# A change to a kernel

A Trainium2 kernel in raw Bass. Each change is traced through the code before it is run; then its result is given, and at the end why.

## The inputs

From the reference program:

~~~python
kernel_name = 'mk_gnn_resnorm_d2_gnn_r8_756aa2'
~~~

The reference program's inputs, by name, type and shape:

~~~text
x: float32 [12500, 256]
src: int32 [212500]
dst: int32 [212500]
edge_attr_4: float32 [212500, 4]
edge_attr_8: float32 [212500, 8]
node_vec1: float32 [12500, 1]
L0_gnn_sc_w0: float32 [64, 64]
L0_gnn_sc_w1: float32 [64, 64]
L0_gnn_lin1_w0: float32 [64, 64]
L0_gnn_lin1_w1: float32 [64, 64]
L0_gnn_fc_w1: float32 [8, 64]
L0_gnn_fc_w2: float32 [64, 256]
L0_gnn_lin2_w00: float32 [64, 64]
L0_gnn_lin2_w01: float32 [64, 64]
L0_gnn_lin2_w10: float32 [64, 64]
L0_gnn_lin2_w11: float32 [64, 64]
L1_gnn_lin_w: float32 [256, 256]
L1_gnn_att: float32 [8, 64]
L1_gnn_ln_w: float32 [256]
L1_gnn_ln_b: float32 [256]
~~~

## The kernel

This version passes the check below. Parts that the changes do not touch are left out, as marked.

~~~python
import math
from contextlib import ExitStack
import concourse.bass as bass
from concourse import mybir
from concourse.alu_op_type import AluOpType as ALU
F32 = mybir.dt.float32
I32 = mybir.dt.int32
ACT = mybir.ActivationFunctionType
AX = mybir.AxisListType.X
P = 128
NODES = 12500
EDGES = 212500
FEAT = 256
MUL = 64
SCALARS = 8
HEADS = 8
HEAD_DIM = FEAT // HEADS
BATCH = 7
BATCHES = 2 * math.ceil(NODES / P / BATCH / 2)
NODE_TILES = BATCHES * BATCH
NODES_PAD = NODE_TILES * P
TILES = 14
HALF = TILES // 2
# ... lines 24 to 26 left out
PER_ROW = EDGES_PAD // P
WINDOW = 128
TABLE = NODES_PAD + WINDOW
ROUNDS = math.ceil(NODES_PAD / WINDOW)
ROUND_BLOCK = 14
# ... lines 32 to 37 stand in the diff
GROUP_SUBS = 4
SUB_TILES = GROUP_SUBS * RUN
SUB_GROUPS = math.ceil(EDGES / (GROUP_SUBS * SUB))
SUBS = SUB_GROUPS * GROUP_SUBS
SUM_WIDE = 10 * MUL
# ... lines 43 to 48 left out
NEG_SLOPE = 0.2
C_S = math.sin(math.pi / 8.0)
C_X = math.cos(math.pi / 8.0)
CONV_SCALE = C_X / math.sqrt(20.0) / math.sqrt(2 * MUL)
SELF_SCALE = C_S / math.sqrt(MUL)
# ... lines 54 to 59 stand in the diff
def in_turns(eng, steps, turn, body, peeled=1):
# ... lines 61 to 66 stand in the diff
def is_pair(i, n):
    return type(i) is int and i == n
def wait_alone(eng, sem, value):
    eng.wait_ge(sem, value)
    eng.nop(nofuse=True)
class Phase:
# ... lines 73 to 77 left out
    def __exit__(self, *e):
        if e[0] is None:
            self.clear()
        return self.stack.__exit__(*e)
    def sb(self, name, shape, dt=F32):
        return self.stack.enter_context(self.nc.sbuf_tensor(f"{self.name}_{name}", shape, dt))
    def ps(self, name, shape, dt=F32):
        return self.stack.enter_context(self.nc.psum_tensor(f"{self.name}_{name}", shape, dt))
    def sem(self, name):
        s = self.stack.enter_context(self.nc.semaphore(f"{self.name}_{name}"))
        self.sems.append(s)
        return s
# ... lines 90 to 94 left out
def constants(nc, io, c):
    with Phase(nc, "const") as ph:
        loaded, ramped, zeroed, made = ph.sem("loaded"), ph.sem("ramped"), ph.sem("zeroed"), ph.sem("made")
        ones = ph.sb("ones", [P, P])
        with nc.Block() as block:
            @block.sync
            def _(sp):
                sp.dma_start(c["factor"][:], io["node_factor"]).then_inc(loaded, 16)
                for name in ("first_dst", "last_dst", "sub_first", "sub_last"):
# ... lines 104 to 115 left out
            def _(dve):
# ... lines 117 to 120 left out
                nc.vector.memset(c["sub_first"][:, 0:1], 0).then_inc(made, 1)
                dve.wait_ge(made, 4)
                for to, last, first in (("reach", "last_dst", "first_dst"), ("sub_reach", "sub_last", "sub_first")):
                    nc.vector.tensor_tensor(c[to][:], c[last][:], c[first][:], ALU.subtract).then_inc(made, 1)
                for to, of in (("step", "first_dst"), ("sub_step", "sub_first")):
                    nc.vector.tensor_tensor(c[to][:], c[of][:, 1:], c[of][:, 0:-1], ALU.subtract).then_inc(made, 1)
                nc.vector.tensor_copy(c["sub_start_f"][:], c["sub_first"][:]).then_inc(made, 1)
# ... lines 128 to 147 left out
def project_sources(nc, io, c, y):
    with Phase(nc, "lin1") as ph:
# ... lines 150 to 158 left out
        with nc.Block() as block:
            @block.sync
            def _(sp):
                def load(s, b):
                    sp.dma_start(xt[:, b].rearrange("p c j n -> p c (j n)"),
                                 xt_dram[:, :, bass.ds(s * BATCH * P, BATCH * P)]).then_inc(x_in[b], 16)
# ... lines 165 to 270 left out
def convolve_edges(nc, io, c, y, sums):
    with Phase(nc, "conv") as ph:
        fc1 = ph.sb("fc1", [P, P])
        fc2 = ph.sb("fc2", [P, 2, 4 * MUL])
        es = ph.sb("es", [P, 2, HALF * P])
        ids = ph.sb("ids", [P, 2, 2 * TILES], I32)
        ea = ph.sb("ea", [P, 2, TILES * 4])
        ht = ph.sb("ht", [P, 2, HALF, P])
        xg = ph.sb("xg", [P, 2, TILES, FEAT])
# ... lines 280 to 285 left out
        agg_s = ph.sb("agg_s", [P, 2, 8 * MUL])
# ... lines 287 to 310 left out
        with Phase(nc, "conv_r") as rs:
            place = place_windows(nc, c, rs, psum_a[0])
            meta_in = [rs.sem(f"meta_in{b}") for b in range(2)]
            rows_in = [[rs.sem(f"rows_in{b}_{k}") for k in range(TILES)] for b in range(2)]
# ... lines 315 to 317 left out
            ad_done, mids_done, agg_done = rs.sem("ad_done"), rs.sem("mids_done"), rs.sem("agg_done")
            copied, added = rs.sem("agg_copied"), rs.sem("added")
            def one_round():
                place()
                with nc.Block() as block:
# ... lines 323 to 340 left out
                    def _(pool):
                        def add_sums(g, b, first):
# ... lines 343 to 345 left out
                            at = pool.value_load(c["start_i"][0:1, bass.ds(g, 1)], min_val=0, max_val=NODES_PAD)
# ... lines 347 to 366 left out
                        for b in range(2):
                            for k in range(TILES):
                                pool.wait_ge(rows_in[b][k], 16 * GROUPS // 2)
                    @block.tensor
                    def _(pe):
                        def hidden(g, b, i, first):
                            pe.wait_ge(meta_in[b], 48 * (i + 1))
# ... lines 374 to 380 left out
                        def weigh(g, b, k, t, first):
                            pe.wait_ge(silu_done, g + 1)
                            if not first:
                                pe.wait_ge(mids_done, t - BANKS + 1)
                            nc.tensor.matmul(psum_w[(TILES * b + k) % BANKS][:, 0:4].rearrange("p q f -> p (q f)"),
                                             ht[:, b, k % HALF], fc2[:, k // HALF], start=True, stop=True,
                                             skip_group_check=True).then_inc(w_done, 1)
                        def pair(i, first, last):
# ... lines 389 to 392 left out
                            for b in range(2):
                                g = 2 * i + b
                                last_g = last and b == 1
                                for k in range(TILES):
# ... lines 397 to 408 left out
                                    pe.wait_ge(mids_done, t + 1)
                                    pe.wait_ge(ad_done, t + 1)
                                    nc.tensor.matmul(psum_a[b][:], sel[:, b, k],
                                                     mids[:, k % HALF].rearrange("p q f -> p (q f)"),
                                                     start=(k == 0), stop=(k == TILES - 1)).then_inc(agg_done, 1)
                        in_pairs(pe, GROUPS, pair)
                    @block.scalar
                    def _(act):
                        def silu(g, b, first):
                            act.wait_ge(h_done, g + 1)
                            if not first:
                                act.wait_ge(w_done, TILES * (g - 1))
                            flat = ht[:, b].rearrange("f k p -> f (k p)")
                            half = HALF * P // 2
                            for q in range(2):
                                a = nc.scalar.activation(flat[:, q * half:(q + 1) * half], psum_h[q][:, 0:half],
                                                         ACT.Silu, scale=1.0 / math.sqrt(SCALARS))
                            a.then_inc(silu_done, 1)
                        def copy_out(g, b, first):
                            act.wait_ge(agg_done, TILES * (g + 1))
                            if not first:
                                act.wait_ge(added, 16 * (g - 1))
                            nc.scalar.activation(agg_s[:, b], psum_a[b][:], ACT.Copy).then_inc(copied, 1)
                        def pair(i, first, last):
                            if first:
                                silu(0, 0, True)
                            for b in range(2):
                                g = 2 * i + b
                                for k in range(TILES):
# ... lines 438 to 443 left out
                                    nc.scalar.activation(mids[:, s, 0:4], raw[:, s, 0:4], ACT.Copy,
                                                         scale=ea[:, b, 4 * k:4 * k + 1]).then_inc(ad_done, 1)
# ... lines 446 to 449 left out
                    def _(dve):
                        def select(g, b, i, half, first):
                            if half == 0:
                                dve.wait_ge(meta_in[b], 48 * (i + 1))
# ... lines 454 to 457 left out
                                if not first:
                                    dve.wait_ge(agg_done, TILES * (g - 1))
# ... lines 460 to 464 left out
                        def dot_products(g, b, i, half):
                            n = 2 * g + half
                            for k in range(half * HALF, (half + 1) * HALF):
                                dve.wait_ge(rows_in[b][k], 16 * (i + 1))
                            shape = [P, HALF, 3, MUL]
                            part = slice(half * HALF, (half + 1) * HALF)
                            e = ea[:, b].rearrange("p (k f) -> p k f", f=4)[:, part, 1:4]
                            nc.vector.tensor_tensor(
                                dots[:], xg[:, b, part, MUL:].rearrange("p k (c f) -> p k c f", c=3),
# ... lines 474 to 480 left out
                        def pair(i, first, last):
# ... lines 482 to 485 left out
                            for b in range(2):
                                g = 2 * i + b
                                last_g = last and b == 1
                                for k in range(TILES):
# ... lines 490 to 492 left out
                                    if not (first and b == 0 and k < HALF):
                                        dve.wait_ge(agg_done, t - HALF + 1)
                                    w = psum_w[(TILES * b + k) % BANKS]
                                    m, x = mids[:, s], xg[:, b, k].rearrange("p (c f) -> p c f", c=4)
# ... lines 497 to 505 left out
                                    nc.vector.tensor_tensor(
                                        m[:, 4:7], raw[:, s, 4:5].to_broadcast([P, 3, MUL]),
                                        ea[:, b, 4 * k + 1:4 * k + 4].unsqueeze(2).to_broadcast([P, 3, MUL]),
                                        ALU.mult).then_inc(mids_done, 1)
                                    if k == 4:
                                        dot_products(g, b, i, 1)
                                    if k in (6, 8) and not last_g:
                                        select(g + 1, 1 - b, i + b, (k - 6) // 2, first and b == 0)
                                    if k == 11 and not last_g:
                                        dot_products(g + 1, 1 - b, i + b, 0)
                        in_pairs(dve, GROUPS, pair)
# ... lines 517 to 523 stand in the diff
    DEPTH = 8
# ... lines 525 to 535 stand in the diff
        agg_s = ph.sb("agg_s", [P, GROUP_SUBS, 4 * MUL])
        row_no = ph.sb("row_no", [P, 1])
        hand = ph.sb("hand", [P, SUBS])
# ... lines 539 to 545 stand in the diff
        psum_a = [ph.ps(f"a{b}", [P, 512]) for b in range(2)]
        psum_own = ph.ps("dve", [P, 512])
        ramp = psum_own[:, 0:ROWS]
# ... lines 549 to 563 stand in the diff
                for m in range(4):
                    nc.gpsimd.iota(row_no[ROWS * m:ROWS * (m + 1)], [[0, 1]], base=0, channel_multiplier=1,
                                   allow_small_or_imprecise_dtypes=True).then_inc(numbered, 1)
            @block.vector
            def _(dve):
                nc.vector.memset(fc1[:], 0.0).then_inc(zeroed, 1)
                nc.vector.memset(es[:], 0.0).then_inc(zeroed, 1)
# ... lines 571 to 575 left out
                nc.vector.tensor_copy(ramp, c["ramp"][:, 0:ROWS]).then_inc(set_up, 1)
                dve.wait_ge(set_up, 3)
                for m in range(4):
                    nc.vector.memset(mask[ROWS * m:ROWS * (m + 1), m:m + 1], 1.0).then_inc(set_up, 1)
# ... lines 580 to 603 left out
            def _(sp):
# ... lines 605 to 613 left out
                sp.dma_start(sums[NODES:NODES_PAD + ROWS, :], zeros[0:NODES_PAD + ROWS - NODES, :])\
                    .then_inc(cleared, 16)
                sp.wait_ge(cleared, 16)
                sp.wait_ge(weights_in, 16 * 8)
        with nc.Block() as block:
            @block.sync
# ... lines 620 to 626 stand in the diff
                                 io["sub_attr"][bass.ds(g, 1)].rearrange("o p k -> (o p) k")).then_inc(meta_in[b], 16)
                    sp.dma_start(es[0:2 * SCALARS, b], io["sub_scalars_t"][:, bass.ds(g * PAIRS * P, PAIRS * P)])\
                        .then_inc(meta_in[b], 16)
# ... lines 630 to 674 stand in the diff
                    if q == 0:
                        pe.wait_ge(meta_in[b], 48 * (i + 1))
                    if not (first and q == 0):
                        pe.wait_ge(silu_done, 2 * g + q)
                    part = slice(q * HALF_PAIRS * P, (q + 1) * HALF_PAIRS * P)
                    nc.tensor.matmul(psum_h[:, 0:HALF_PAIRS * P], fc1[:], es[:, b, part], start=True,
                                     stop=True).then_inc(h_done, 1)
                def weigh(g, b, u, early):
                    n = PAIRS * g + u
                    if u % HALF_PAIRS == 0:
                        pe.wait_ge(silu_done, 2 * g + 1 + u // HALF_PAIRS)
                    if not early:
                        pe.wait_ge(mids_done, 2 * n - 2)
                    for h in range(2):
                        part = slice(h * MUL, (h + 1) * MUL)
                        mm = nc.tensor.matmul(psum_w[:, 2 * (u % 2) + h, 0:4 * MUL], ht[part, b % 2, u], fc2[part],
                                              start=True, stop=True, skip_group_check=True)
                    mm.then_inc(w_done, 1)
                def add_up(g, b, i, k):
                    s, j = k // RUN, k % RUN
                    t = SUB_TILES * g + k
                    a = psum_a[s % 2]
                    x = mids[:, (SUB_TILES * b + k) % DEPTH]
                    if j == 0 and not (not has(i, b, -1) and s < 2):
                        pe.wait_ge(copied, GROUP_SUBS * g + s - 1)
                    pe.wait_ge(sel_done, t + 1)
                    pe.wait_ge(mids_done, t + 1)
                    for m in range(4):
                        w, of = (4 * MUL, x[:, 0:4]) if m == 0 else (2 * MUL, x[:, 3 + m::4 - m])
                        mm = nc.tensor.matmul(a[ROWS * m:ROWS * (m + 1), 0:w].rearrange("p (q f) -> p q f", f=MUL),
                                              sel[:, b % 2, k, m], of, start=(j == 0), stop=False,
                                              skip_group_check=True)
                    mm.then_inc(agg_done, 1)
                def hand_on(g, b, i, s):
                    if s > 0 or has(i, b, -1):
                        if s == 0:
                            pe.wait_ge(hand_done, g + 1)
                        pe.wait_ge(copied, GROUP_SUBS * g + s)
                        for m in range(4):
                            w = 4 * MUL if m == 0 else 2 * MUL
                            mm = nc.tensor.matmul(psum_a[s % 2][ROWS * m:ROWS * m + 1, 0:w], hand_col[:, b, s, m:m + 1],
                                                  agg_s[:, (s - 1) % GROUP_SUBS, 0:w], start=False, stop=True,
                                                  skip_group_check=True)
                        mm.then_inc(summed, 1)
                    else:
                        pe.wait_ge(hand_done, 1)
                        pe.wait_ge(agg_done, RUN)
                        pe.nop().then_inc(summed, 1)
                def turn(i):
                    if type(i) is int and i == 0:
# ... lines 725 to 747 stand in the diff
                def silu(g, b, q, early):
                    act.wait_ge(h_done, 2 * g + q + 1)
                    if q == 0 and not early:
                        act.wait_ge(w_done, PAIRS * (g - 1))
                    nc.scalar.activation(ht[:, b % 2, q * HALF_PAIRS:(q + 1) * HALF_PAIRS].rearrange("f u p -> f (u p)"),
                                         psum_h[:, 0:HALF_PAIRS * P], ACT.Silu, scale=1.0 / math.sqrt(SCALARS))\
                        .then_inc(silu_done, 1)
                def copy_out(g, s, early):
# ... lines 756 to 774 stand in the diff
            def _(dve):
                def place(g, b, i):
                    dve.wait_ge(meta_in[b], 48 * (i + 1))
                    shape = [P, GROUP_SUBS, RUN]
                    nc.vector.tensor_tensor(
                        rel[:, b % 2].rearrange("p (s j) -> p s j", j=RUN), ids[:, b, 1].rearrange("p (s j) -> p s j", j=RUN),
                        start_b[:, bass.ds(GROUP_SUBS * g, GROUP_SUBS)].unsqueeze(2).to_broadcast(shape),
                        ALU.subtract).then_inc(rel_done, 1)
                    shape = [P, GROUP_SUBS, 4]
                    nc.vector.tensor_tensor(
                        hand_col[:, b], hand[:, bass.ds(GROUP_SUBS * g, GROUP_SUBS)].unsqueeze(2).to_broadcast(shape),
                        mask[:].unsqueeze(1).to_broadcast(shape), ALU.mult).then_inc(hand_done, 1)
                def select(g, b, k, early):
                    if k == 0:
                        dve.wait_ge(rel_done, g + 1)
                    if not early:
                        dve.wait_ge(agg_done, SUB_TILES * (g - 2) + k + 1)
                    shape = [P, 4, ROWS]
                    nc.vector.scalar_tensor_tensor(
                        out=sel[:, b % 2, k], in0=ramp.unsqueeze(1).to_broadcast(shape), scalar=rel[:, b % 2, k:k + 1],
                        in1=ea[:, b, k].unsqueeze(2).to_broadcast(shape), op0=ALU.is_equal,
                        op1=ALU.mult).then_inc(sel_done, 1)
                def products(g, b, i, u):
                    n, t, d = PAIRS * g + u, SUB_TILES * g + 2 * u, (SUB_TILES * b + 2 * u) % DEPTH
                    dve.wait_ge(w_done, n + 1)
                    if has(i, b, -1) or 2 * u >= DEPTH:
                        dve.wait_ge(agg_done, t + 2 - DEPTH)
                    for k in (2 * u, 2 * u + 1):
                        dve.wait_ge(rows_in[b][k], 16 * (i + 1))
                    w = psum_w[:, 2 * (u % 2):2 * (u % 2) + 2, 0:4 * MUL].rearrange("p h (q f) -> p h q f", f=MUL)
                    nc.vector.tensor_tensor(
                        mids[:, d:d + 2, 0::7], w[:, :, 0:2],
                        xg[:, b, 2 * u:2 * u + 2, 0:MUL].unsqueeze(2).to_broadcast([P, 2, 2, MUL]), ALU.mult)
                    shape = [P, 2, 3, MUL]
                    for h in range(2):
                        nc.vector.tensor_tensor(
                            mids[:, d + h, 1:7].rearrange("p (q c) f -> p q c f", q=2),
                            w[:, h, 2:4].unsqueeze(2).to_broadcast(shape),
                            xg[:, b, 2 * u + h, MUL:].rearrange("p (c f) -> p c f", c=3).unsqueeze(1)
                            .to_broadcast(shape), ALU.mult).then_inc(mids_done, 1)
                def turn(i):
                    if type(i) is int and i == 0:
# ... lines 817 to 828 stand in the diff
                            products(g, b, i, u)
                            if more:
                                for k in (2 * u, 2 * u + 1):
                                    select(g + 1, after, k, not has(i, b, -1))
                in_subs(dve, turn)
def end_convolution(nc, io, c, sums, x1, xpa, att, chunks):
    TURN = 2 * BATCH - 1
    PAIR = 2 * BATCH
    with Phase(nc, f"mid{chunks}") as ph:
# ... lines 838 to 840 left out
        lin2 = ph.sb("lin2", [P, 6, P])
# ... lines 842 to 847 left out
        rows = ph.sb("rows", [P, 2, BATCH, chunks, P])
        rows_t = ph.sb("rows_t", [P, 2, chunks, P])
# ... lines 850 to 858 left out
        buffers = 2 if chunks == 4 else 1
# ... lines 860 to 865 left out
        stored = [ph.sem(f"stored{b}") for b in range(2)]
# ... lines 867 to 873 left out
        with nc.Block() as block:
            @block.sync
            def _(sp):
# ... lines 877 to 883 left out
                third = (0, 1, w10) if chunks == 4 else (0, 0, w01)
                fourth = (1, 0, w10) if chunks == 4 else (1, 1, w10)
# ... lines 886 to 888 left out
                block_matrix(sp, w_in, lin2_raw[:, 3 if chunks == 4 else 2, :], [fourth])
                block_matrix(sp, w_in, lin2_raw[:, 4, :], [(1, 0, w01)])
                block_matrix(sp, w_in, lin2_raw[:, 5, :], [(0, 1, w10)])
                sp.dma_start(att[NODES_PAD:TABLE, :], att_zero[:]).then_inc(att_out, 16)
                with nc.allow_non_contiguous_dma(reason="columns of the attention's block matrix, once"):
                    for h in range(HEADS):
                        at = h * HEAD_DIM % P
# ... lines 896 to 901 left out
            def _(dve):
# ... lines 903 to 908 left out
                nc.vector.tensor_scalar(lin2[:], lin2_raw[:], CONV_SCALE, None, ALU.mult).then_inc(w_made, 1)
# ... lines 910 to 927 left out
        with nc.Block() as block:
            @block.sync
            def _(sp):
                def load(s, b):
                    sp.dma_start(rows[:, b].rearrange("p j q f -> p (j q f)"), batch_rows(sums, s))\
                        .then_inc(x_in[b], 16)
                    sp.dma_start(xt[:, b].rearrange("p c j n -> p c (j n)"),
                                 xt_dram[:, :, bass.ds(s * BATCH * P, BATCH * P)]).then_inc(x_in[b], 16)
                    sp.dma_start(xn[:, b].rearrange("p j f -> p (j f)"), batch_rows(io["x"], s)).then_inc(x_in[b], 16)
# ... lines 937 to 942 left out
                def pair(i, first, last):
                    if first:
                        load(0, 0)
                        load(1, 1)
                    for b in range(2):
                        s = 2 * i + b
                        if not last:
                            wait_alone(sp, pre_done, BATCH * (s + 1))
                            load(s + 2, b)
                        wait_alone(sp, out_done, BATCH * (s + 1))
                        sp.dma_start(batch_rows(x1, s), out[:, b].rearrange("p j f -> p (j f)")).then_inc(stored[b], 16)
# ... lines 954 to 958 left out
                for b in range(2):
                    sp.wait_ge(stored[b], 16 * BATCHES // 2)
                    sp.wait_ge(proj_stored[b], 32 * BATCHES // 2)
            @block.tensor
            def _(pe):
                def pair(i, first, last):
                    def step(t, n, exists):
                        if exists(0):
# ... lines 967 to 971 left out
                            for q in range(chunks):
                                mm = nc.tensor.transpose(psum_s[n % buffers][:, q], rows[:, b, j, q], c["ident"][:])
                            mm.then_inc(s_turned, 1)
                        if exists(1):
# ... lines 976 to 980 left out
                            z = psum_z[r]
                            if chunks == 4:
                                for q in (2, 3):
                                    nc.tensor.matmul(z[:, 0:FEAT], rows_t[:, r, q],
# ... lines 985 to 995 stand in the diff
                                mm = nc.tensor.matmul(z[:, h * P:(h + 1) * P], xt[:, b, h, j], w_self[:, h],
                                                      start=False, stop=True, skip_group_check=True)
                            mm.then_inc(z_done, 1)
                        if exists(TURN):
# ... lines 1000 to 1020 left out
            def _(act):
                def pair(i, first, last):
                    def step(t, n, exists):
                        if exists(0):
# ... lines 1025 to 1027 left out
                            nc.scalar.activation(rows_t[:, n % 2], psum_s[n % buffers][:, 0:chunks], ACT.Copy).then_inc(s_copied, 1)
# ... lines 1029 to 1052 left out
            def _(dve):
                def pair(i, first, last):
                    def step(t, n, exists):
# ... lines 1056 to 1076 left out
                        if n % BATCH == 4 and exists(BATCH + 4):
# ... lines 1078 to 1081 left out
                            if exists(BATCH + 4 + PAIR):
                                dve.wait_ge(stored[b], 16 * (i + (n - BATCH) // PAIR))
# ... lines 1084 to 1090 left out
def source_maxima(nc, io, c, att, scores):
    with Phase(nc, "maxima") as ph:
# ... lines 1093 to 1116 left out
        rows_in = [[ph.sem(f"rows_in{b}_{k}") for k in range(TILES)] for b in range(2)]
# ... lines 1118 to 1228 left out
def attend_edges(nc, io, c, xpa, att, scores, sums):
    with Phase(nc, "att") as ph:
        ids = ph.sb("ids", [P, 2, 2 * TILES], I32)
        sc = ph.sb("sc", [P, 2, TILES, 2, HEADS])
        ai = ph.sb("ai", [WINDOW, 2, HEADS])
        xg = ph.sb("xg", [P, 2, TILES, FEAT + HEADS])
        agg_s = ph.sb("agg_s", [P, 2, FEAT + HEADS])
# ... lines 1236 to 1244 left out
        meta_in = [ph.sem(f"meta_in{b}") for b in range(2)]
        rows_in = [[ph.sem(f"rows_in{b}_{k}") for k in range(TILES)] for b in range(2)]
# ... lines 1247 to 1249 left out
        msg_done, agg_done = ph.sem("msg_done"), ph.sem("agg_done")
        copied, added = ph.sem("agg_copied"), ph.sem("added")
        place = place_windows(nc, c, ph, psum_a[0])
        def one_round():
            place()
            with nc.Block() as block:
                @block.sync
                def _(sp):
                    def pair(i, first, last):
                        for b in range(2):
# ... lines 1260 to 1267 left out
                            at = sp.value_load(c["start_i"][0:1, bass.ds(g, 1)], min_val=0, max_val=NODES_PAD)
# ... lines 1269 to 1271 left out
                def _(pool):
                    def add_sums(g, b, first):
# ... lines 1274 to 1276 left out
                        at = pool.value_load(c["start_i"][0:1, bass.ds(g, 1)], min_val=0, max_val=NODES_PAD)
# ... lines 1278 to 1421 left out
def attend_in_order(nc, io, c, xpa, att, sums):
    LINE = TILES + 2
    WIDE = FEAT + HEADS
    QUARTS = math.ceil(TILES / 4)
    PARTS = ((0, 4), (4, 8), (8, 11), (11, 14))
    with Phase(nc, "ord") as ph:
        ids = ph.sb("ids", [P, TURN, 2 * TILES], I32)
        near = ph.sb("near", [P, TURN, 2, TILES], I32)
        ai = ph.sb("ai", [WINDOW, TURN, HEADS])
        xg = ph.sb("xg", [P, TURN, TILES, WIDE])
        agg_s = ph.sb("agg_s", [P, 2, WIDE])
# ... lines 1433 to 1438 left out
        hand_col = ph.sb("hand_col", [P, TURN])
# ... lines 1440 to 1465 left out
        meta_in = [ph.sem(f"meta_in{b}") for b in range(TURN)]
        rows_in = [[ph.sem(f"rows_in{b}_{k}") for k in range(TILES)] for b in range(TURN)]
# ... lines 1468 to 1478 left out
        msg_done, agg_done, summed = ph.sem("msg_done"), ph.sem("agg_done"), ph.sem("summed")
        copied, stored = ph.sem("agg_copied"), ph.sem("stored")
# ... lines 1481 to 1486 left out
        def has(i, b, d):
            return type(i) is not int or 0 <= TURN * i + b + d < ATT_GROUPS
# ... lines 1489 to 1521 left out
        with nc.Block() as block:
            @block.sync
            def _(sp):
                def load(g, b, first):
                    if not first:
                        wait_alone(sp, below_done, g - TURN + 1)
                    sp.dma_start(ids[:, b], io["ids"][bass.ds(g, 1)].rearrange("o p k -> (o p) k"))\
                        .then_inc(meta_in[b], 16)
                    sp.dma_start(near[:, b].rearrange("p d k -> p (d k)"),
                                 io["near"][bass.ds(g, 1)].rearrange("o p k -> (o p) k")).then_inc(meta_in[b], 16)
                    at = sp.value_load(c["start_i"][0:1, bass.ds(g, 1)], min_val=0, max_val=NODES_PAD)
                    sp.dma_start(ai[:, b], att[bass.ds(at, WINDOW), HEADS:2 * HEADS]).then_inc(meta_in[b], 16)
                def store(g, b, first):
                    wait_alone(sp, copied, g + 1)
                    if not first:
                        wait_alone(sp, stored, 16 * g)
                    at = sp.value_load(c["start_i"][0:1, bass.ds(g, 1)], min_val=0, max_val=NODES_PAD)
                    sp.dma_start(sums[bass.ds(at, WINDOW), :], agg_s[:, b % 2]).then_inc(stored, 16)
# ... lines 1540 to 1570 left out
            def _(pe):
# ... lines 1572 to 1605 left out
                def hand_on(g, b, second):
# ... lines 1607 to 1612 left out
                    nc.tensor.matmul(psum_hand[:, WIDE:WIDE + HEADS], c["ident"][:, P - 1:P],
                                     tops[:, (b - 1) % TURN, 1], start=True, stop=True,
                                     skip_group_check=True).then_inc(handed, 1)
                def add_up(g, b, i, k):
                    pe.wait_ge(msg_done, TILES * g + k + 1)
                    nc.tensor.matmul(psum_a[b % 2][:, 0:WIDE], sel[:, b, k], xg[:, b, k], start=(k == 0),
                                     stop=(k == TILES - 1 and not has(i, b, -1)),
                                     skip_group_check=True).then_inc(agg_done, 1)
                def turn(i):
# ... lines 1622 to 1628 left out
                    for b in range(TURN):
# ... lines 1630 to 1632 left out
                        more = has(i, b, 1)
                        after, after_i = (b + 1) % TURN, i + (b + 1) // TURN
# ... lines 1635 to 1649 left out
                        if has(i, b, -1):
                            pe.wait_ge(carry_done, g)
                            nc.tensor.matmul(psum_a[b % 2][:, 0:WIDE], first_row[:], carry[:], start=False, stop=True,
                                             skip_group_check=True).then_inc(summed, 1)
# ... lines 1654 to 1658 left out
            def _(act):
# ... lines 1660 to 1684 left out
                def turn(i):
# ... lines 1686 to 1690 left out
                    for b in range(TURN):
# ... lines 1692 to 1694 left out
                        more = has(i, b, 1)
# ... lines 1696 to 1802 left out
                def weigh(g, b, part):
                    if part == 0:
                        dve.wait_ge(prob_done, g + 1)
                    k0, k1 = PARTS[part]
                    x = xg[:, b, k0:k1, 0:FEAT].rearrange("p k (h d) -> p k h d", h=HEADS)
                    nc.vector.tensor_tensor(
                        x, x, prob[:, k0:k1].unsqueeze(3).to_broadcast([P, k1 - k0, HEADS, HEAD_DIM]),
                        ALU.mult).then_inc(msg_done, k1 - k0)
# ... lines 1811 to 1863 left out
        rows_in = [ph.sem(f"rows_in{b}") for b in range(2)]
        x_in = [ph.sem(f"x_in{b}") for b in range(2)]
        stored = [ph.sem(f"stored{b}") for b in range(2)]
# ... lines 1867 to 1877 left out
                def load(s, b):
                    sp.dma_start(rows[:, b].rearrange(flat), batch_rows(heads, s)).then_inc(rows_in[b], 16)
                    sp.dma_start(xn[:, b].rearrange(flat), batch_rows(x1, s)).then_inc(x_in[b], 16)
                def store(s, b):
                    wait_alone(sp, out_done, s + 1)
                    sp.dma_start(batch_rows(out_dram, s), res[:, b].rearrange(flat)).then_inc(stored[b], 16)
# ... lines 1884 to 1998 left out
    sums = scratch("sum_rows", [TABLE, 8 * MUL])
# ... lines 2000 to 2102 left out
~~~

## The check

Each version is built for the chip and then run in the instruction-level simulator with its race detector on. The run must end, and the outputs must be finite and agree with the reference within bounds. A version can fail by a data race, a semaphore race, a deadlock, NaN or inf, wrong values, a read of memory that it has not written, or a refusal by the build. The simulator fills memory that was never written with NaN and refuses most reads of bytes that still belong to an earlier tile.

## Change 1, to the kernel above

~~~diff
--- before.py
+++ after.py
@@ -32,6 +32,7 @@
 BANKS = 4
 AHEAD = 3
 TURN = 4
+SUB_TURN = 2
 RUN = 3
 SUB = RUN * P
 ROWS = 32
@@ -54,6 +55,7 @@
 def in_pairs(eng, steps, body, peeled=1):
     for i in range(peeled):
         body(i, i == 0, False)
+    eng.addr_align(256, max_nops=32)
     with eng.Fori(peeled, steps // 2 - 1) as i:
         body(i, False, False)
     body(steps // 2 - 1, False, True)
@@ -61,6 +63,7 @@
     last = math.ceil(steps / turn) - 1
     for i in range(peeled):
         body(i)
+    eng.addr_align(256, max_nops=32)
     with eng.Fori(peeled, last) as i:
         body(i)
     body(last)
@@ -517,7 +520,7 @@
                 rs.clear()
             rounds(nc, c, one_round)
 def in_subs(eng, body, peeled=1):
-    in_turns(eng, SUB_GROUPS, TURN, body, peeled)
+    in_turns(eng, SUB_GROUPS, SUB_TURN, body, peeled)
 def convolve_in_order(nc, io, c, y, sums):
     PAIRS = SUB_TILES // 2
     HALF_PAIRS = PAIRS // 2
@@ -525,11 +528,11 @@
     with Phase(nc, "sub") as ph:
         fc1 = ph.sb("fc1", [P, P])
         fc2 = ph.sb("fc2", [P, 4 * MUL])
-        es = ph.sb("es", [P, TURN, PAIRS * P])
-        ids = ph.sb("ids", [P, TURN, 2, SUB_TILES], I32)
-        ea = ph.sb("ea", [P, TURN, SUB_TILES, 4])
+        es = ph.sb("es", [P, SUB_TURN, PAIRS * P])
+        ids = ph.sb("ids", [P, SUB_TURN, 2, SUB_TILES], I32)
+        ea = ph.sb("ea", [P, SUB_TURN, SUB_TILES, 4])
         ht = ph.sb("ht", [P, 2, PAIRS, P])
-        xg = ph.sb("xg", [P, TURN, SUB_TILES, FEAT])
+        xg = ph.sb("xg", [P, SUB_TURN, SUB_TILES, FEAT])
         rel = ph.sb("rel", [P, 2, SUB_TILES])
         sel = ph.sb("sel", [P, 2, SUB_TILES, 4, ROWS])
         mids = ph.sb("mids", [P, DEPTH, 8, MUL])
@@ -539,7 +542,7 @@
         step_f = ph.sb("step_f", [P, SUBS])
         start_b = ph.sb("start_b", [P, SUBS])
         mask = ph.sb("mask", [P, 4])
-        hand_col = ph.sb("hand_col", [P, TURN, GROUP_SUBS, 4])
+        hand_col = ph.sb("hand_col", [P, SUB_TURN, GROUP_SUBS, 4])
         zeros = ph.sb("zeros", [P, SUM_WIDE])
         psum_h = ph.ps("h", [P, 512])
         psum_w = ph.ps("w", [P, 4, 512])
@@ -549,15 +552,15 @@
         zeroed, weights_in, scaled = ph.sem("zeroed"), ph.sem("weights_in"), ph.sem("scaled")
         numbered, spread, stepped, set_up = ph.sem("numbered"), ph.sem("spread"), ph.sem("stepped"), ph.sem("set_up")
         cleared = ph.sem("cleared")
-        meta_in = [ph.sem(f"meta_in{b}") for b in range(TURN)]
-        rows_in = [[ph.sem(f"rows_in{b}_{k}") for k in range(SUB_TILES)] for b in range(TURN)]
+        meta_in = [ph.sem(f"meta_in{b}") for b in range(SUB_TURN)]
+        rows_in = [[ph.sem(f"rows_in{b}_{k}") for k in range(SUB_TILES)] for b in range(SUB_TURN)]
         h_done, silu_done, w_done = ph.sem("h_done"), ph.sem("silu_done"), ph.sem("w_done")
         rel_done, sel_done, mids_done = ph.sem("rel_done"), ph.sem("sel_done"), ph.sem("mids_done")
         hand_done, agg_done, summed = ph.sem("hand_done"), ph.sem("agg_done"), ph.sem("summed")
         copied = ph.sem("agg_copied")
         stored = [ph.sem(f"stored{s}") for s in range(GROUP_SUBS)]
         def has(i, b, d):
-            return type(i) is not int or 0 <= TURN * i + b + d < SUB_GROUPS
+            return type(i) is not int or 0 <= SUB_TURN * i + b + d < SUB_GROUPS
         with nc.Block() as block:
             @block.gpsimd
             def _(pool):
@@ -620,7 +623,7 @@
             def _(sp):
                 def load(g, b, first):
                     if not first:
-                        wait_alone(sp, agg_done, SUB_TILES * (g - TURN + 1))
+                        wait_alone(sp, agg_done, SUB_TILES * (g - SUB_TURN + 1))
                     sp.dma_start(ids[:, b].rearrange("p d k -> p (d k)"),
                                  io["sub_ids"][bass.ds(g, 1)].rearrange("o p k -> (o p) k")).then_inc(meta_in[b], 16)
                     sp.dma_start(ea[:, b].rearrange("p k f -> p (k f)"),
@@ -630,45 +633,44 @@
                 def store(g, first):
                     for s in range(GROUP_SUBS):
                         n = GROUP_SUBS * g + s
+                        at = sp.value_load(c["sub_first"][0:1, bass.ds(n, 1)], min_val=0, max_val=NODES_PAD)
                         wait_alone(sp, copied, n + 1)
                         if not (first and s == 0):
-                            wait_alone(sp, stored[s - 1], 64 * (g + 1 if s > 0 else g))
-                        at = sp.value_load(c["sub_first"][0:1, bass.ds(n, 1)], min_val=0, max_val=NODES_PAD)
-                        for m in range(4):
-                            w, col = (4 * MUL, 0) if m == 0 else (2 * MUL, 2 * MUL * (m + 1))
-                            sp.dma_start(sums[bass.ds(at, ROWS), col:col + w],
-                                         agg_s[ROWS * m:ROWS * (m + 1), s, 0:w]).then_inc(stored[s], 16)
+                            wait_alone(sp, stored[s - 1], 32 * (g + 1 if s > 0 else g))
+                        sp.dma_start(sums[bass.ds(at, ROWS), 0:8 * MUL].rearrange("r (m f) -> m r f", m=4),
+                                     agg_s[:, s, 0:2 * MUL]).then_inc(stored[s], 16)
+                        sp.dma_start(sums[bass.ds(at, ROWS), 8 * MUL:], agg_s[0:ROWS, s, 2 * MUL:]).then_inc(stored[s], 16)
                 def turn(i):
-                    for b in range(TURN):
-                        g = TURN * i + b
+                    for b in range(SUB_TURN):
+                        g = SUB_TURN * i + b
                         if has(i, b, 0):
-                            load(g, b, not has(i, b, -TURN))
-                        if has(i, b, -TURN):
-                            store(g - TURN, not has(i, b, -TURN - 1))
+                            load(g, b, not has(i, b, -SUB_TURN))
+                        if has(i, b, -SUB_TURN):
+                            store(g - SUB_TURN, not has(i, b, -SUB_TURN - 1))
                     if type(i) is int and i > 1:
-                        for g in range(TURN * i, SUB_GROUPS):
+                        for g in range(SUB_TURN * i, SUB_GROUPS):
                             store(g, False)
                         for s in range(GROUP_SUBS):
-                            sp.wait_ge(stored[s], 64 * SUB_GROUPS)
+                            sp.wait_ge(stored[s], 32 * SUB_GROUPS)
                 in_subs(sp, turn, 2)
             @block.gpsimd
             def _(pool):
                 def turn(i):
-                    for b in range(TURN):
-                        g = TURN * i + b
+                    for b in range(SUB_TURN):
+                        g = SUB_TURN * i + b
                         if not has(i, b, 0):
                             break
                         wait_alone(pool, meta_in[b], 48 * (i + 1))
                         for k in range(SUB_TILES):
-                            if has(i, b, -TURN):
-                                wait_alone(pool, mids_done, SUB_TILES * (g - TURN) + k + 1)
+                            if has(i, b, -SUB_TURN):
+                                wait_alone(pool, mids_done, SUB_TILES * (g - SUB_TURN) + k + 1)
                             nc.gpsimd.indirect_dma_start(xg[:, b, k], None, y,
                                                          bass.IndirectOffsetOnAxis(ids[:, b, 0, k:k + 1], 0))\
                                 .then_inc(rows_in[b][k], 16)
                 in_subs(pool, turn)
-                for b in range(TURN):
+                for b in range(SUB_TURN):
                     for k in range(SUB_TILES):
-                        pool.wait_ge(rows_in[b][k], 16 * len(range(b, SUB_GROUPS, TURN)))
+                        pool.wait_ge(rows_in[b][k], 16 * len(range(b, SUB_GROUPS, SUB_TURN)))
             @block.tensor
             def _(pe):
                 def hidden(g, b, i, q, first):
@@ -725,23 +727,24 @@
                         hidden(0, 0, 0, 0, True)
                         hidden(0, 0, 0, 1, True)
                         weigh(0, 0, 0, True)
-                    for b in range(TURN):
-                        g = TURN * i + b
+                        weigh(0, 0, 1, True)
+                    for b in range(SUB_TURN):
+                        g = SUB_TURN * i + b
                         if not has(i, b, 0):
                             break
                         more = has(i, b, 1)
-                        after, after_i = (b + 1) % TURN, i + (b + 1) // TURN
+                        after, after_i = (b + 1) % SUB_TURN, i + (b + 1) // SUB_TURN
                         for u in range(PAIRS):
                             if u in (1, 3) and more:
                                 hidden(g + 1, after, after_i, u // 2, False)
-                            if u + 1 < PAIRS:
-                                weigh(g, b, u + 1, u == 0 and not has(i, b, -1))
-                            elif more:
-                                weigh(g + 1, after, 0, False)
                             for k in (2 * u, 2 * u + 1):
                                 add_up(g, b, i, k)
                                 if k % RUN == RUN - 1:
                                     hand_on(g, b, i, k // RUN)
+                                if k == 2 * u and u + 2 < PAIRS:
+                                    weigh(g, b, u + 2, False)
+                                elif k == 2 * u and more:
+                                    weigh(g + 1, after, u + 2 - PAIRS, False)
                 in_subs(pe, turn)
             @block.scalar
             def _(act):
@@ -756,19 +759,19 @@
                     n = GROUP_SUBS * g + s
                     act.wait_ge(summed, n + 1)
                     if not early:
-                        act.wait_ge(stored[s], 64 * g)
+                        act.wait_ge(stored[s], 32 * g)
                     nc.scalar.activation(agg_s[:, s], psum_a[s % 2][:, 0:4 * MUL], ACT.Copy).then_inc(copied, 1)
                 def turn(i):
                     if type(i) is int and i == 0:
                         silu(0, 0, 0, True)
                         silu(0, 0, 1, True)
-                    for b in range(TURN):
-                        g = TURN * i + b
+                    for b in range(SUB_TURN):
+                        g = SUB_TURN * i + b
                         if not has(i, b, 0):
                             break
                         for s in range(GROUP_SUBS):
                             if s in (1, 2) and has(i, b, 1):
-                                silu(g + 1, (b + 1) % TURN, s - 1, not has(i, b, -1))
+                                silu(g + 1, (b + 1) % SUB_TURN, s - 1, not has(i, b, -1))
                             copy_out(g, s, not has(i, b, -1))
                 in_subs(act, turn)
             @block.vector
@@ -817,12 +820,12 @@
                         place(0, 0, 0)
                         for k in range(SUB_TILES):
                             select(0, 0, k, True)
-                    for b in range(TURN):
-                        g = TURN * i + b
+                    for b in range(SUB_TURN):
+                        g = SUB_TURN * i + b
                         if not has(i, b, 0):
                             break
                         more = has(i, b, 1)
-                        after, after_i = (b + 1) % TURN, i + (b + 1) // TURN
+                        after, after_i = (b + 1) % SUB_TURN, i + (b + 1) // SUB_TURN
                         if more:
                             place(g + 1, after, after_i)
                         for u in range(PAIRS):
@@ -985,11 +988,11 @@
                                                      lin2[:, 2 * q - 2:2 * q].rearrange("p h f -> p (h f)"),
                                                      start=(q == 2), stop=False, skip_group_check=True)
                             for h in range(2):
-                                nc.tensor.matmul(z[:, h * P:(h + 1) * P], rows_t[:, r, h], lin2[:, h],
-                                                 start=(chunks == 5 and h == 0), stop=False, skip_group_check=True)
-                            for q in range(2, chunks if chunks == 5 else 2):
+                                nc.tensor.matmul(z[:, h * P:(h + 1) * P], rows_t[:, r, h * (chunks - 1) if chunks == 5 else h],
+                                                 lin2[:, h], start=(chunks == 5 and h == 0), stop=False, skip_group_check=True)
+                            for q in range(1, 4 if chunks == 5 else 1):
                                 nc.tensor.matmul(
-                                    z[:, 0:FEAT].rearrange("p (q f) -> p q f", f=MUL)[:, 0:q:q - 1], rows_t[:, r, q],
+                                    z[:, 0:FEAT].rearrange("p (q f) -> p q f", f=MUL)[:, 0:q + 1:q], rows_t[:, r, q],
                                     lin2[:, 2].rearrange("p (q f) -> p q f", f=MUL), start=False, stop=False,
                                     skip_group_check=True)
                             for h in range(2):
~~~

### Trace

1. The diff, in order.
 - `SUB_TURN = 2` is added. `eng.addr_align(256, max_nops=32)` goes before the `Fori` of `in_pairs` and of `in_turns`.
 - `in_subs` uses SUB_TURN, so `es`, `ids`, `ea`, `xg`, `hand_col`, `meta_in`, `rows_in` and `has` go from four slots to two.
 - `load` waits on `agg_done` at `SUB_TILES * (g - SUB_TURN + 1)`.
 - `store` uses two DMAs instead of four, with 32 per group in `stored`, a new column layout in `sums`, and an earlier `value_load`.
 - The pool and its final waits use SUB_TURN.
 - PE issues `weigh` two pairs ahead, after the first `add_up` of a pair.
 - ACT waits on `stored` in 32s. DVE slots follow SUB_TURN.
 - `end_convolution` re-indexes chunks of `rows_t`.

2. Trip counts. SUB_GROUPS = ceil(212500/1536) = 139, so the last turn is 69. Turn 69 has g=138 at b=0, and b=1 gives g=139, which does not exist. SP peels i=0 and i=1. It stores group 0 at i=1 (`first` true, since 2-3 < 0) and 136 and 137 at i=69, and the tail loop stores 138. In the dynamic trips, g runs up to 137 and g+1 = 138 exists. Every group is loaded and stored once.

3. Does the new store layout match its reader? The first DMA views columns 0:512 as 4 x 32 x 128 and takes partitions 32m..32m+31, columns 0:128. The second takes partitions 0..31, columns 128:256, into 512:640. The chunks are therefore m0-low, m1, m2, m3, m0-high. The reader takes `h * (chunks - 1)`, that is 0 and 4, for the two halves, and q=1..3 with output columns {0,q}. Before, q=2..4 went to {0,q-1}. The same products result. With chunks 4 the range is empty and the index is h. Element counts are 16384 on each side of the first DMA and 4096 on the second. The SBUF source takes its partitions from dim 0, and the reshaping is on the DRAM side. Values agree.

4. Do the counts of `stored` agree? Two DMAs of 16 make 32. Sub s waits for `stored[s-1]` at 32*(g+1), or `stored[3]` at 32*g for s=0. ACT waits for 32*g before rewriting `agg_s[:, s]`, and the end waits 32*139. The moved `value_load` reads only the constant `sub_first`. This closes.

5. Can the deeper `weigh` overwrite `psum_w` too early? It waits `mids_done >= 2n-2`, so products through pair n-2, the last reader of that parity, are done. For g=0, pairs 0 and 1 go to separate parities with no earlier reader in this Block. At u=4 of group g, `weigh(g+1,0)` waits silu_done 2g+3. ACT reaches that after `copy_out(g,0)`, whose `summed` comes at k=2. `weigh(g+1,1)` waits mids_done 12g+12, after products(g,5), which needs only `w_done` 6g+6, already issued at u=3, and agg_done 12g+4. No cycle.

6. Does the two-slot load deadlock? DVE at the start of group g calls `place(g+1)`, which waits for load(g+1). That load waits agg_done 12g. DVE has already issued all products and selects for group g-1. PE for g-1 needs copies gated by stores of g-2, and SP issues store(g-2) before load(g+1). It can proceed.

7. Are the reused slots free? Load(g+1) rewrites slot (g+1)%2, last used by group g-1. `es` was read by earlier matmuls. `ea` and `ids` half 1 were read before the `sel_done` increments that PE waited on. The gather's `ids` were finished before the `rows_in` waits that precede `mids_done`. All lie behind agg_done 12g. `xg` is guarded per tile by mids_done 12(g-1)+k+1 for group g+1. These close.

8. `hand_col[:, b]` is different, since DVE writes it in `place` and PE reads it in `hand_on`. Who orders the write in place(g+1) after the last read of the slot? The readers are hand_on(g-1, s) for s=0..3, at k=2, 5, 8 and 11. In PE's loop:
 `add_up(g, b, i, k)`
 `if k % RUN == RUN - 1:`
 `hand_on(g, b, i, k // RUN)`
 So hand_on(g-1,3) is issued after add_up(g-1,11), and add_up's last matmul carries the increment taking agg_done to 12g. The hand_on matmuls increment only `summed`, and first wait `copied >= 4(g-1)+3`.

9. Waits DVE has passed before that write: `dve.wait_ge(meta_in[b], 48 * (i + 1))` in place(g+1). SP started that load after agg_done 12g and, before it, store(g-2), which waited `copied` up to 4(g-1) only. Store(g-1) comes after load(g+1). DVE's earlier waits give products(g-1,5): w_done 6g and agg_done 12(g-1)+4; and select(g,11): agg_done 12(g-1). None lies after hand_on(g-1,3).

10. Concrete case: g=1. SP load(2) waits agg_done 12. PE raises it at add_up(0,11), then hand_on(0,3) waits copied 3 and reads `hand_col[:, 0, 3, m:m+1]`. DVE's place(2) waits meta_in[0] >= 96 and writes all of `hand_col[:, 0]`, columns s=3 included. `summed` 4 goes to ACT alone before that. The DMA's fixed cost of about 2 µs, as the Trainium skill's DMA page states, makes the read likely to finish first, but a duration is not a wait. With four slots the previous reader was hand_on(g-3,3), ahead of add_up in group g-2, which the agg_done wait of select(g,11) covers, matmuls completing in program order by the skill's TensorE page.

11. Remaining: the pool's `len(range(b, 139, 2))` gives 70 and 69, matching the loads. `addr_align` only pads instructions by its name; the Trainium skill does not say more.

12. Weighing. Values, counts and progress hold. The one open place is `hand_col`: a PE read and a DVE write of the same SBUF bytes with no chain of waits between them, in every group from g=1. Its values would likely stay right in time, but a detector that follows orderings should report it. The forecast is a data race.

Verdict before the run: it fails with a data race (chance of passing: 16 in 100).

### Result

The version failed with a data race.

~~~text
RaceCondition: Single-core race (core 0)
WRITE(sub_hand_col) without proper synchronization with prior op READ(sub_hand_col) which is PE instruction #275, but this WRITE is only synchronized with PE instructions through #274.
Prior Instruction I-1968 :  PE Matmult wait:S[sub_agg_copied]>=3 out=[dt.float32@sub_a1_set:[[512, 1], [1, 256]]] in=[dt.float32@sub_agg_s_set+512:[[1024, 128], [1, 256]], dt.float32@sub_hand_col_set+12:[[32, 128], [1, 1]]] start_tensor_calc=False stop_tensor_calc=True tile_size=(128, 32) tile_position=(0, 0) 
Current Instruction I-2839 : DVE TensorTensor out=[dt.float32@sub_hand_col_set:[[32, 128], [1, 16]]] in=[dt.float32@sub_hand_set+8:[[556, 128], [1, 4], [0, 4]], dt.float32@sub_mask_set:[[4, 128], [0, 4], [1, 4]]] op=AluOpType.mult  update:S[sub_hand_done]++1
~~~

## Trying a fix

Steps 8 to 10 found this fault. WRITE I-2839 is `place(2)`; READ I-1968, PE #275 with `agg_copied` >= 3, is `hand_on(0,3)`, and DVE is synchronized only through #274. A repair can make `place` wait on `summed` through the slot's previous group, keeping two slots.

~~~diff
--- before.py
+++ after.py
@@ -779,4 +779,6 @@
                 def place(g, b, i):
                     dve.wait_ge(meta_in[b], 48 * (i + 1))
+                    if has(i, b, -SUB_TURN):
+                        dve.wait_ge(summed, GROUP_SUBS * (g - 1))
                     shape = [P, GROUP_SUBS, RUN]
                     nc.vector.tensor_tensor(
~~~

Every `hand_on` raises `summed` once, so `place(2)` waits for 4, the increment on the last matmul of `hand_on(0,3)`; later groups follow alike. The new risk is a deadlock: `hand_on(g-1,3)` needs `copied`, `store(g-2)` and `mids_done` 12g, none of which needs `place(g+1)`. A second fault hidden by the first, in the stores or the left-out lines, remains the larger doubt. Chance of passing: 85 in 100.

The patched version passed the check.

The pass confirms the cause for the simulator; the patched version was not run on a chip. The `summed` wait cures the fault, keeps two slots, and raised no deadlock. It gives up an overlap: in `place` it also stands ahead of the `rel` write, which PE never reads, so DVE holds that write and `products(g, b, i, 0)` back too. Just before the `hand_col` write would free `rel`.

## Why change 1 failed

The rule is on the Trainium skill's architecture page: engines synchronize only through semaphores, and unsynchronized access to the same memory is a real hazard. Between two engines, as here, a slot is free only behind an increment that its last reader carries or precedes. With four slots the old `agg_done` waits in `select` supplied that; with two they end a group too early. A chip has no other ordering here; whether the DMA delay hides it was not run.

The trace in hindsight. Steps 8 to 10 decided it, and step 10 names the exact pair. Step 5 is false in "needs only `w_done` 6g+6": `products` also waits `rows_in[b][k]` for k = 10 and 11. Step 12 is false in "in every group from g=1": `place(g + 1)` needs `more`, so the reuse runs for g = 1 to 137, not 138. Step 11 reads `addr_align` by its name, a guess. The pass of the patched version, which keeps the two slots, the 32-count stores, the early `weigh` and the chunk order, settles those doubts for the simulator.

To carry over. When a ring of slots shrinks, take each buffer in it and find its last reader; a count that a semaphore reaches by an instruction issued before that reader, here `agg_done` 12g ahead of `hand_on(g-1,3)`, does not by itself free the slot.
